# A change to a kernel

A Trainium2 kernel in raw Bass. Each change is traced through the code before it is run; then its result is given, and at the end why.

## The inputs

From the reference program:

~~~python
kernel_name = 'mk_gnn_preln_d4_gnn_r16_1fc772'
~~~

The reference program's inputs, by name, type and shape:

~~~text
x: float32 [6250, 128]
src: int32 [206250]
dst: int32 [206250]
edge_attr_64: float32 [206250, 64]
edge_type_8: int32 [206250]
edge_type_9: int32 [206250]
edge_weight: float32 [206250]
edge_weight1: float32 [206250, 1]
L0_gnn_weight: float32 [8, 128, 128]
L0_gnn_gate_weight: float32 [8, 128, 1]
L1_gnn_We1: float32 [64, 128]
L1_gnn_be1: float32 [128]
L1_gnn_We2: float32 [128, 128]
L1_gnn_be2: float32 [128]
L1_gnn_Wt: float32 [1, 128]
L1_gnn_bt: float32 [128]
L1_gnn_Wn1: float32 [256, 128]
L1_gnn_bn1: float32 [128]
L1_gnn_Wn2: float32 [128, 128]
L1_gnn_bn2: float32 [128]
L2_gnn_W_msg: float32 [128, 128]
L2_gnn_b_msg: float32 [128]
L2_gnn_edge_embed: float32 [9, 128]
L2_gnn_W_ih: float32 [384, 128]
L2_gnn_W_hh: float32 [384, 128]
L2_gnn_b_ih: float32 [384]
L2_gnn_b_hh: float32 [384]
L3_gnn_W1: float32 [128, 128]
L3_gnn_b1: float32 [128]
L3_gnn_W2: float32 [128, 128]
L3_gnn_b2: float32 [128]
L3_gnn_W3: float32 [128, 128]
L3_gnn_b3: float32 [128]
~~~

## The kernel

This version passes the check below. Parts that the changes do not touch are left out, as marked.

~~~python
import concourse.bass as bass
from concourse import mybir
from contextlib import ExitStack
F32 = mybir.dt.float32
I32 = mybir.dt.int32
ALU = mybir.AluOpType
ACT = mybir.ActivationFunctionType
AXX = mybir.AxisListType.X
P = 128
N = 6250
E = 206250
D = 128
NT = -(-N // P)
NP = NT * P
J = 4
CH = J * P
NB = 4
ROUNDS = -(-E // (CH * NB))
# ... lines 19 to 27 left out
EPS = 1e-5
# ... lines 29 to 32 left out
GW = NT * GD
# ... lines 34 to 36 left out
PW = NT * PAIR
# ... lines 38 to 50 left out
PIECES = 7
PT = NT // PIECES
NCH = 512
BF16 = mybir.dt.bfloat16
# ... lines 55 to 60 stand in the diff
        used = []
        def sem(stack, name):
# ... lines 63 to 73 left out
        x = sbuf(root, "x", [P, NT, D])
        type_mem = sbuf(root, "type_mem", [P, ACCW])
        typeT = type_mem[0:TP, :]
        ident = sbuf(root, "ident", [P, P])
        ident_b = sbuf(root, "ident_b", [P, P], BF16)
        mean = sbuf(root, "mean", [P, NT])
        ssq = sbuf(root, "ssq", [P, NT])
        var = sbuf(root, "var", [P, NT])
        std = sbuf(root, "std", [P, NT])
        rstd = sbuf(root, "rstd", [P, NT])
        dinv = sbuf(root, "dinv", [P, NT])
        square = sbuf(root, "square", [P, 2, PT, D])
        ones = sbuf(root, "ones", [P, P])
        h = sbuf(root, "h", [P, NT, D])
        parts_mem = sbuf(root, "parts", [P, 3 * NT * D // 2])
# ... lines 89 to 112 left out
        def piece(k):
            return slice(k * PT, (k + 1) * PT)
        def norm_vector(dve, s, h, extra_scale=None, between=lambda k: None):
            nc.vector.tensor_reduce(mean[:, :], x[:, :, :], AXX, ALU.add).then_inc(s["summed"], 1)
            dve.wait_ge(s["summed"], 1)
            nc.vector.tensor_scalar(mean[:, :], mean[:, :], 1.0 / D, None, ALU.mult).then_inc(s["mean"], 1)
            dve.wait_ge(s["mean"], 1)
            for k in range(PIECES):
                nc.vector.tensor_tensor(h[:, piece(k), :], x[:, piece(k), :],
                                        mean[:, piece(k)].unsqueeze(2).to_broadcast([P, PT, D]),
                                        ALU.subtract).then_inc(s["centered"], 1)
            for k in range(PIECES):
                dve.wait_ge(s["squared"], k + 1)
                nc.vector.tensor_reduce(ssq[:, piece(k)], square[:, k % 2, :, :], AXX, ALU.add).then_inc(s["reduced"], 1)
            dve.wait_ge(s["reduced"], PIECES)
            nc.vector.tensor_scalar(var[:, :], ssq[:, :], 1.0 / D, EPS, ALU.mult, ALU.add).then_inc(s["var"], 1)
            dve.wait_ge(s["std"], 1)
            nc.vector.reciprocal(rstd[:, :], std[:, :]).then_inc(s["rstd"], 1)
            dve.wait_ge(s["rstd"], 1)
            if extra_scale is not None:
                nc.vector.tensor_tensor(rstd[:, :], rstd[:, :], extra_scale[:, :], ALU.mult).then_inc(s["rstd"], 1)
                dve.wait_ge(s["rstd"], 2)
            for k in range(PIECES):
                dve.wait_ge(s["relu"], k + 1)
                nc.vector.tensor_tensor(h[:, piece(k), :], h[:, piece(k), :],
                                        rstd[:, piece(k)].unsqueeze(2).to_broadcast([P, PT, D]),
                                        ALU.mult).then_inc(s["h"], 1)
                between(k)
        def norm_scalar(act, s, h):
            for k in range(PIECES + 1):
                if k < PIECES:
                    act.wait_ge(s["centered"], k + 1)
                    if k >= 2:
                        act.wait_ge(s["reduced"], k - 1)
                    nc.scalar.activation(square[:, k % 2, :, :], h[:, piece(k), :], ACT.Square).then_inc(s["squared"], 1)
                if k >= 1:
                    act.wait_ge(s["squared"], k)
                    nc.scalar.activation(h[:, piece(k - 1), :], h[:, piece(k - 1), :], ACT.Relu).then_inc(s["relu"], 1)
            act.wait_ge(s["var"], 1)
            nc.scalar.activation(std[:, :], var[:, :], ACT.Sqrt).then_inc(s["std"], 1)
# ... lines 153 to 163 left out
        def more_windows_tensor(pe, s, q, span, rows, onehot, win, counts=None, onehot_b=None, drained=False):
# ... lines 165 to 183 left out
        def open_weighted_window(s, c, onehot, weight, columns):
            for j in range(J):
                last = nc.vector.tensor_scalar(onehot[:, j, :], columns, dst_rel[:, bass.ds(c * J + j, 1)],
                                               weight[:, bass.ds(c * J + j, 1)], ALU.is_equal, ALU.mult)
# ... lines 188 to 190 left out
        def add_window(at, win, counts):
            if counts:
                nc.vector.tensor_tensor(typeT[:, bass.ds(at, W)], typeT[:, bass.ds(at, W)],
                                        win[0:TP, W:2 * W], ALU.add)
            return nc.vector.tensor_tensor(acc[:, bass.ds(at, W)], acc[:, bass.ds(at, W)],
                                           win[:, 0:W], ALU.add)
        def close_window(dve, s, q, first, c, least, span, onehot, win, weight=None, counts=False, ahead=1):
# ... lines 198 to 200 left out
            with dve.If(span > W - 1):
                dve.reg_mov(first, least)
                with dve.Fori(1, (span >> 6) + 1) as w:
# ... lines 204 to 210 left out
                    dve.reg_add(first, first, W)
                    dve.sem_inc(s["x_onehot"], 1)
                    dve.wait_ge(s["x_window"], n + 1)
                    at = dve.snap(first, min_val=0, max_val=NP)
# ... lines 215 to 218 left out
        WINDOW_SEMS = ("onehot", "added", "window", "cleared", "chunk_done", "begun",
                       "x_onehot", "x_window", "x_made", "x_weighed", "x_added")
# ... lines 221 to 226 stand in the diff
        rows0_in = [root.enter_context(nc.semaphore(f"rows0_in{b}")) for b in range(2 * NB)]
        rows1_in = [root.enter_context(nc.semaphore(f"rows1_in{b}")) for b in range(2 * NB)]
        passes = []
        weights_in = [root.enter_context(nc.semaphore("weights_in"))]
# ... lines 231 to 234 left out
        def gathers():
            passes.append(len(passes) * 16 * J * ROUNDS)
# ... lines 237 to 245 left out
        with ExitStack() as l0:
# ... lines 247 to 258 left out
            record = sbuf(l0, "record", [1, ROUNDS, 3, GPR], I32)
            w0 = acc[:, 3 * COLS:3 * COLS + R * D]
            g0 = sbuf(l0, "g0", [P, R])
            with ExitStack() as st:
                dst_rows = type_mem[0:ROUNDS, 0:NB * CH].bitcast(I32)
                later = type_mem[0:ROUNDS, NB * CH:2 * NB * CH].bitcast(I32)
# ... lines 265 to 317 left out
                s_rows, s_cols, s_src, s_rel, s_x, s_w, s_last, s_next = (
                    sem(st, f"in_{n}") for n in ("rows", "cols", "src", "rel", "x", "w", "last", "next"))
                s_far, s_later, s_repeat = (sem(st, f"setup_{n}") for n in ("far", "later", "repeat"))
                s_ends, s_low, s_high, s_span, s_meta_out, s_meta_in, s_base_in, s_ready, s_id = (
                    sem(st, f"setup_{n}") for n in
                    ("ends", "low", "high", "span", "meta_out", "meta_in", "base_in", "ready", "id"))
                s_word, s_turned, s_rows_t, s_table, s_marks_out, s_below, s_round = (
                    sem(st, f"setup_{n}") for n in ("word", "turned", "rows_t", "table", "marks_out", "below", "round"))
                s_fall, s_sum, s_unsorted, s_last_of, s_cover, s_mark, s_window, s_mark_out, s_mark_in = (
                    sem(st, f"setup_{n}") for n in ("fall", "sum", "unsorted", "last_of", "cover", "mark", "window",
                                                    "mark_out", "mark_in"))
                s_more, s_gout, s_g_out, s_g_in, s_part, s_pair, s_flip, s_key = (
                    sem(st, f"setup_{n}") for n in ("more", "gout", "g_out", "g_in", "part", "pair", "flip", "key"))
# ... lines 331 to 335 left out
                norm0 = norm_sems(st, "n0")
# ... lines 337 to 342 left out
                def _(sp):
                    sp.dma_start(dst_cols[:, :], A["dst_cols"]).then_inc(s_cols, 16)
                    sp.dma_start(last_row, A["dst_cols"][P - 1:P, :].to_broadcast([P, COLS])).then_inc(s_last, 16)
                    sp.dma_start(src_idx[:, :], A["src_cols"]).then_inc(s_src, 16)
                    for k in range(MPT):
                        to = flat_marks[0:ROUNDS * MPR].rearrange("(r s c) -> r s c", s=MPT, c=NB * J)[:, k, :]
# ... lines 349 to 352 left out
                    at = BLOCKS * P * P * 2
                    sp.dma_start(flat_table[at:at + (MPT - 1) * step].rearrange("(s n) -> s n", n=step)[:, 0:2 * (P - MARK)],
# ... lines 355 to 366 stand in the diff
                        sp.dma_start(next_first[0:ROUNDS - 1, :],
                                     A["dst_rows"].rearrange("(p k) e -> p (k e)", k=NB)[1:ROUNDS, 0:1]).then_inc(s_next, 16)
# ... lines 369 to 373 left out
                    def store(first, end):
                        for t in range(first, end):
                            sp.wait_ge(s_out, t + 1)
# ... lines 377 to 386 stand in the diff
                                 .rearrange("(r k) -> r k", k=per)).then_inc(s_mark_in, 16)
# ... lines 388 to 411 stand in the diff
                        sp.wait_ge(s_store[k], 16 * len(range(k, NT, 3)))
                @block.scalar
                def _(act):
# ... lines 415 to 420 left out
                    for b in range(0, BLOCKS, 2):
                        n = min(2, BLOCKS - b)
                        act.wait_ge(s_turned, 2 * (b + n))
# ... lines 424 to 430 stand in the diff
                                act.wait_ge(s_T, t + 1)
                                if t >= 2:
                                    act.wait_ge(s_prod, t - 1)
                                nc.scalar.activation(hT[:, t % 2, :], pT[:, t % 2, 0:P], ACT.Copy).then_inc(s_hT, 1)
                            if 1 <= t <= NT:
# ... lines 436 to 441 left out
                            if t >= 2:
# ... lines 443 to 447 left out
                                for r in range(R // 2, R):
                                    last = nc.scalar.activation(out[u % 3][:, r, :],
                                                                pW[:, 2 * (u % 2) + 1, (r - R // 2) * D:(r - R // 2 + 1) * D],
                                                                ACT.Copy, scale=gate[:, u % 2, r:r + 1])
                                last.then_inc(s_out_b, 1)
                    def flip(m):
                        ks = range(2 * m, min(2 * m + 2, PCOLS))
                        act.wait_ge(s_flip, m + 1)
                        nc.scalar.activation(
# ... lines 457 to 470 stand in the diff
                @block.tensor
                def _(pe):
# ... lines 473 to 481 left out
                    def turn(t):
                        if t % PT == 0:
                            pe.wait_ge(norm0["h"], t // PT + 1)
# ... lines 485 to 498 left out
                    def step(first, end):
                        for t in range(first, end):
                            if t < NT:
                                turn(t)
                            if t >= 1:
                                product(t - 1)
# ... lines 505 to 508 left out
                    def flip(m):
# ... lines 510 to 515 left out
                        for w, source in enumerate((pair_lo, pair_hi)):
                            for n, k in enumerate(ks):
                                at = (w * len(ks) + n) * P
                                last = nc.tensor.matmul(pS[:, m % 2, at:at + P], source[:, k, :],
# ... lines 520 to 547 stand in the diff
                    pool.memset(far_marks[:, :], 2 * NP).then_inc(s_far, 1)
                    pool.memset(no_edges[:, :], 0).then_inc(s_far, 1)
# ... lines 550 to 593 left out
                def _(dve):
# ... lines 595 to 597 left out
                    nc.vector.scalar_tensor_tensor(rest_dst[:, 0:COLS], a_bit, -1.0 / (2 * P), dst_cols[:, :],
                                                   ALU.mult, ALU.add).then_inc(s_word, 1)
# ... lines 600 to 604 left out
                    nc.vector.tensor_tensor(rest_hi[:, :], a_tile, a_bit, ALU.add).then_inc(s_word, 1)
                    dve.wait_ge(s_word, 5)
                    dve.wait_ge(s_id, 7)
                    nc.vector.scalar_tensor_tensor(packed[:, 0:COLS], a_low, 1.0, rest_hi[:, :],
                                                   ALU.mult, ALU.add).then_inc(s_word, 1)
                    def pairs(n):
                        return pair_at[:, :].unsqueeze(2).to_broadcast([P, PCOLS, n])
                    dve.wait_ge(s_last, 16)
                    nc.vector.tensor_tensor(below, last_row[:, NB * J - 1:COLS:NB * J].unsqueeze(1).to_broadcast([P, PCOLS, ROUNDS]),
                                            pairs(ROUNDS), ALU.is_lt).then_inc(s_below, 1)
                    dve.wait_ge(s_below, 1)
                    with nc.allow_low_precision(reason="a count of rounds, at most 101"):
                        nc.vector.tensor_reduce(round_of[:, :], below, AXX, ALU.add).then_inc(s_round, 1)
                    def gates(first, end):
                        for t in range(first, end):
                            if t >= 3:
                                dve.wait_ge(s_store[t % 3], 16 * (t // 3))
                            dve.wait_ge(s_gate, t + 1)
                            dve.wait_ge(s_prod, t + 1)
# ... lines 624 to 644 stand in the diff
                    dve.wait_ge(s_fall, 3)
# ... lines 646 to 655 stand in the diff
                                                   ALU.mult, ALU.add).then_inc(s_mark, 1)
                    dve.wait_ge(s_sum, 1)
                    nc.vector.tensor_reduce(unsorted[:, 0:1], pS[:, 1, 0:2], AXX, ALU.max).then_inc(s_unsorted, 1)
# ... lines 659 to 661 left out
                    nc.vector.tensor_scalar(unsorted[:, 1:2], unsorted[:, 0:1], float(MARKS), None, ALU.mult).then_inc(s_unsorted, 1)
# ... lines 663 to 666 left out
                    nc.vector.tensor_scalar(start[:, 1, :], start[:, 0, :], MPT - 1, None, ALU.bitwise_and).then_inc(s_below, 1)
                    nc.vector.tensor_scalar(start[:, 2, :], start[:, 0, :], 2, None, ALU.logical_shift_right).then_inc(s_below, 1)
# ... lines 669 to 700 stand in the diff
                        low_ks = low_of[:, i % 2, 0:len(ks), :]
                        dve.wait_ge(s_edges[i], 16 * len(ks))
                        nc.vector.tensor_scalar(low_ks, edges_of[:, both_ks, :, 0], 2 * P - 1, None,
                                                ALU.bitwise_and).then_inc(s_part, 1)
                        dve.wait_ge(s_part, i + 1)
                        nc.vector.tensor_tensor(pair_hi[:, both_ks, :], edges_of[:, both_ks, :, 0], low_ks,
                                                ALU.subtract).then_inc(s_pair, 1)
                        for n, k in enumerate(ks):
                            nc.vector.scalar_tensor_tensor(pair_lo[:, k, :], edges_of[:, k, :, 1], pair_at[:, k:k + 1],
# ... lines 710 to 738 stand in the diff
                    nc.vector.tensor_copy(marks_int[:, :], marks_row[:, :]).then_inc(s_more, 1)
                    dve.wait_ge(s_more, 2)
                    nc.vector.tensor_reduce(most[:, :], widths[:, :].rearrange("r (q j) -> r q j", j=PPG), AXX, ALU.max).then_inc(s_more, 1)
# ... lines 742 to 744 left out
                    nc.vector.tensor_scalar(tiles_of[:, 1, :], marks_int[:, PPG:per + 1:PPG], float(COLS - 1), 1.0,
                                            ALU.min, ALU.add).then_inc(s_more, 1)
# ... lines 747 to 749 left out
                    nc.vector.tensor_scalar(unsorted[:, 1:2], unsorted[:, 0:1], float(COLS), None, ALU.mult).then_inc(s_unsorted, 1)
                    dve.wait_ge(s_more, 8)
                    nc.vector.tensor_tensor(tiles_of[:, 1, :], tiles_of[:, 1, :], most[:, :], ALU.mult).then_inc(s_more, 1)
                    dve.wait_ge(s_more, 9)
                    dve.wait_ge(s_unsorted, 4)
                    nc.vector.tensor_scalar(gout[:, 1, :], tiles_of[:, 1, :], unsorted[0:GROUNDS, 1:2], None, ALU.max).then_inc(s_gout, 1)
# ... lines 756 to 768 stand in the diff
                u = {"iota": psum(st, f"{tag}_iota"),
                     "lo_hot": lend(depth * PPC * P // 2, BF16).rearrange("p (k j c) -> p k j c", k=depth, c=P),
                     "rest_lo_hot": lend(PPG * P // 2, BF16).rearrange("p (j c) -> p j c", c=P)}
                spare = square[:, :, :, :].rearrange("p a t d -> p (a t d)")
# ... lines 773 to 785 left out
            def make_pairs(dve, s, n, half, at, u):
                dve.wait_ge(s["taken"], n * 2 + 2)
                nc.vector.tensor_tensor(u["lo_hot"][:, half, :, :], u["iota"][:, 0:P].unsqueeze(1).to_broadcast([P, PPC, P]),
                                        key_both[:, 0, bass.ds(at, PPC)].unsqueeze(2).to_broadcast([P, PPC, P]), ALU.is_equal)
                nc.vector.tensor_tensor(u["hi_hot"][:, half, :, :], u["iota"][:, P:P + PW].unsqueeze(1).to_broadcast([P, PPC, PW]),
                                        key_both[:, 1, bass.ds(at, PPC)].unsqueeze(2).to_broadcast([P, PPC, PW]),
                                        ALU.is_equal).then_inc(s["made"], 1)
            def make_rest(dve, s, r, t, o, k, more_tiles, u):
                with dve.If(more_tiles > 0):
                    dve.load([t], record[0:1, bass.ds(o, 1), 0:1, k:k + 1].rearrange("a b c d -> a (b c d)"))
                    with dve.Fori(0, more_tiles):
# ... lines 797 to 801 left out
                        nc.vector.tensor_scalar(u["key"][:, 1:1 + PPG], iota_pair[:, :], u["key"][:, 0:1],
                                                rest_lo[:, bass.ds(tile, 1)], ALU.is_equal, ALU.mult).then_inc(s["y_keyed"], 1)
# ... lines 804 to 838 left out
            with ExitStack() as st:
# ... lines 840 to 883 left out
                def _(pe):
# ... lines 885 to 890 left out
                    def one_round(half, o, before, groups):
                        more_tiles, _, span = load_record(pe, regs, o, groups)
                        for b in range(NB):
# ... lines 894 to 903 left out
                            more_windows_tensor(pe, s, q, span[b], *sources, drained=True)
# ... lines 905 to 910 left out
                def _(dve):
                    q = dve.alloc_register("e0_dve_q")
                    first = dve.alloc_register("e0_dve_first")
# ... lines 914 to 929 left out
                    def one_round(o, groups, opened=NB, paired=NB):
                        more_tiles, least, span = load_record(dve, regs, o, groups)
# ... lines 932 to 978 left out
            with ExitStack() as st:
# ... lines 980 to 994 left out
                def _(sp):
# ... lines 996 to 998 left out
                    def store(h_at, cols, groups):
                        sp.wait_ge(s["split"], groups)
                        for k in range(2):
                            sp.dma_start(A["counts"][bass.ds(h_at + (k + 1) * HALVES, 1), :, :]
                                         .rearrange("a p (t d) -> (a p) t d", d=HALF)[:, :, 0:cols],
                                         digits[k][:, :, 0:cols]).then_inc(s["stored"], 16)
# ... lines 1005 to 1029 left out
                def _(dve):
# ... lines 1031 to 1035 left out
                    nc.vector.tensor_reduce(flag[:, :], pF[0:1, 0:P], AXX, ALU.max).then_inc(s["flag"], 1)
# ... lines 1037 to 1075 left out
        with ExitStack() as st:
# ... lines 1077 to 1082 left out
            s_w, s_T, s_relu, s_x, s_U, s_hT, s_prod, s_out, s_store, s_xh, s_w2 = (
                sem(st, f"n1_{n}") for n in ("w", "T", "sum_relu", "x", "U", "hT", "prod", "out", "store", "xh", "w2"))
# ... lines 1085 to 1087 left out
            def _(sp):
# ... lines 1089 to 1094 left out
                sp.dma_start(bn1_row[:, :], A["bn1"].unsqueeze(0).to_broadcast([P, D])).then_inc(s_w, 16)
                sp.dma_start(bn2_row[:, 0:D], A["bn2"].unsqueeze(0).to_broadcast([TP, D])).then_inc(s_w, 16)
                with nc.allow_non_contiguous_dma(reason="four columns of biases, once"):
                    for k, name in enumerate(("be1", "be2", "wt", "bt")):
                        sp.dma_start(cols1[:, k:k + 1], A[name].unsqueeze(1)).then_inc(s_w2, 16)
# ... lines 1100 to 1150 left out
            def _(dve):
                for q in range(QUADS):
                    tiles = slice(quad(q)[0], quad(q)[-1] + 1)
                    dve.wait_ge(s_relu, q + 1)
                    nc.vector.tensor_tensor(x[:, tiles, :], x[:, tiles, :], relu_sum[:, q % 2, 0:len(quad(q)), :],
                                            ALU.add).then_inc(s_x, 1)
# ... lines 1157 to 1159 left out
                nc.vector.tensor_tensor(x[:, :, :], x[:, :, :], h[:, :, :], ALU.add).then_inc(s_xh, 1)
                dve.wait_ge(s_xh, 1)
                for q in range(QUADS):
# ... lines 1163 to 1165 left out
                    nc.vector.tensor_tensor(h[:, tiles, :], pO[:, q % 2, 0:n * D].rearrange("p (t d) -> p t d", d=D),
                                            bn1_row[:, :].unsqueeze(1).to_broadcast([P, n, D]),
                                            ALU.add).then_inc(s_out, 1)
        with ExitStack() as st:
# ... lines 1170 to 1218 left out
            def _(sp):
                def load(half, r):
# ... lines 1221 to 1223 left out
                    sp.dma_start(time_in[:, half, :, :].rearrange("p b e -> p (b e)"),
                                 A["time_rows"].rearrange("(r b) e -> r (b e)", b=NB)[bass.ds(r, 1), :]
                                 .to_broadcast([P, NB * CH])).then_inc(times_in[half], 16)
# ... lines 1227 to 1234 left out
                sp.dma_start(meta[:, :, :], A["meta"].unsqueeze(0)).then_inc(s["meta_in"], 16)
# ... lines 1236 to 1307 left out
            def _(act):
                def step(c, b, edge):
                    if live(c - MSG, edge):
                        act.wait_ge(s["z"], c - MSG + 1)
                        nc.scalar.activation(msg[:, (b - MSG) % NB, :, :].rearrange("p j d -> p (j d)"),
                                             z[:, (b - MSG) % 2, :], ACT.Relu).then_inc(s["msg"], 1)
                    if live(c, edge):
                        at, count = loaded_of(c, b)
                        if b % NB == 0:
                            act.wait_ge(times_in[at], count)
                        if not edge or c >= NB:
                            act.wait_ge(s["ef"], c - NB + 1)
                        nc.scalar.activation(tw[:, b % NB, :], time_in[:, at, b % NB, :], ACT.Sigmoid,
                                             bias=cols1[:, 3:4], scale=cols1[:, 2:3]).then_inc(s["tw"], 1)
                        act.wait_ge(s["p1"], c + 1)
                        if not edge or c >= NB:
                            act.wait_ge(s["p2"], c - NB + 1)
                        nc.scalar.activation(hid[:, b % NB, :], p1[:, b % 2, :], ACT.Relu,
                                             bias=cols1[:, 0:1]).then_inc(s["hid"], 1)
                run_steps(act, step)
            @block.vector
            def _(dve):
                q = dve.alloc_register("e1_dve_q")
                first = dve.alloc_register("e1_dve_first")
# ... lines 1332 to 1344 left out
                def step(c, b, edge):
                    if live(c - Z, edge):
# ... lines 1347 to 1352 left out
                        nc.vector.tensor_tensor(z[:, k, :], p3[:, (b - 1) % 2, :],
                                                rows[:, slot, :, :].rearrange("p j d -> p (j d)"),
                                                ALU.add).then_inc(s["z"], 1)
                    if live(c - EF, edge):
# ... lines 1357 to 1359 left out
                        nc.vector.scalar_tensor_tensor(ef[:, k, :], p2[:, (b - 1) % 2, :], cols1[:, 1:2], tw[:, k, :],
                                                       ALU.add, ALU.mult).then_inc(s["ef"], 1)
# ... lines 1362 to 1368 left out
                    if live(c - ADD, edge):
                        least, span = (v[held_at(c, b, edge, ADD)] for v in m)
# ... lines 1371 to 1377 left out
        with ExitStack() as st:
            gap = sbuf(st, "n2_gap", [P, 3, 3, D])
            pO = psum(st, "p2O", [P, 4, BANK])
            s_ones, s_O, s_x, s_sum, s_centered, s_squared, s_ssq, s_var, s_std, s_rstd, s_h = (
                sem(st, f"n2_{n}") for n in ("ones", "O", "x", "sum", "centered", "squared", "ssq", "var", "std", "rstd", "h"))
# ... lines 1383 to 1406 left out
            def _(dve):
                for u in range(THIRDS + 3):
                    if u < THIRDS:
# ... lines 1410 to 1413 left out
                        nc.vector.tensor_tensor(of(x, u), of(x, u), got[:, :, 0:D], ALU.add).then_inc(s_x, 1)
# ... lines 1415 to 1451 left out
            def _(act):
                def part(k, w, source):
# ... lines 1454 to 1546 left out
        def load_counts(sp, s, loaded, ring, digit_ring, last=None):
# ... lines 1548 to 1607 left out
        with ExitStack() as l2:
            parts = left_parts
            with ExitStack() as st:
# ... lines 1611 to 1688 left out
                    def step(c, k, tiles, before):
                        if before:
                            u = c - 1
                            width = before * P
                            act.wait_ge(s["MT"], u + 1)
                            nc.scalar.activation(mT[:, 0:width], pM[:, 0:width], ACT.Copy)
                            nc.scalar.activation(hT[:, 0:width], pT[:, 0:width], ACT.Copy).then_inc(s["mh"], 1)
                            act.wait_ge(s["rz_in"], u + 1)
                            nc.scalar.activation(rz[:, 0:before, :], rz[:, 0:before, :], ACT.Sigmoid).then_inc(s["rz"], 1)
                            act.wait_ge(s["pre"], u + 1)
                            nc.scalar.activation(new[:, 0:before, :], pre[:, 0:before, :], ACT.Tanh).then_inc(s["new"], 1)
                            act.wait_ge(s["x"], u + 1)
                            act.wait_ge(s["centered"], u + 1)
                            nc.scalar.activation(square[:, 0, 0:before, :], h[:, bass.ds(u * 4, before), :],
                                                 ACT.Square).then_inc(s["squared"], 1)
                        if tiles:
                            act.wait_ge(s["used"], c * PIECES + 2 * PIECES)
                            nc.scalar.activation(agg[:, k, 0:tiles * P], sums[:, k, 0:tiles * P],
                                                 ACT.Copy).then_inc(s["out"], 1)
                    run_chunks(step)(act)
                @block.vector
                def _(dve):
# ... lines 1711 to 1714 left out
                    def step(c, k, tiles, before):
                        if before:
                            gru(c - 1, before)
                        if tiles:
                            nc.vector.tensor_copy(held[:, k, 0:tiles, :],
                                                  h[:, bass.ds(c * 4, tiles), :]).then_inc(s["held"], 1)
                        if before:
                            center(c - 1, before)
                    def center(u, before):
                        at = bass.ds(u * 4, before)
                        dve.wait_ge(s["x"], u + 1)
                        nc.vector.tensor_reduce(mean[:, at], x[:, at, :], AXX, ALU.add).then_inc(s["summed"], 1)
                        dve.wait_ge(s["summed"], u + 1)
                        nc.vector.scalar_tensor_tensor(h[:, at, :], mean[:, at].unsqueeze(2).to_broadcast([P, before, D]),
                                                       -1.0 / D, x[:, at, :], ALU.mult, ALU.add).then_inc(s["centered"], 1)
                        dve.wait_ge(s["squared"], u + 1)
                        nc.vector.tensor_reduce(ssq[:, at], square[:, 0, 0:before, :], AXX, ALU.add).then_inc(s["ssq"], 1)
# ... lines 1732 to 1764 left out
        with ExitStack() as st:
# ... lines 1766 to 1816 left out
                    def step(c, half, tiles, before):
                        k = (half + conv) % 2
                        if not before:
                            if conv == 0:
                                product(pe, s, above, counts_loaded[conv], ring, digit_ring, parts[0], sums, c, k, tiles, True,
                                        (s_part[2], [j + 1 for j in range(PIECES)]))
                                pe.wait_ge(weights_in[0], w_base + 32 * CONVS)
                            else:
                                chunks = [(j * PT + PT - 1) // (NCH // P) + 1 for j in range(PIECES)]
                                product(pe, s, above, counts_loaded[conv], ring, digit_ring, parts[conv % 2], sums, c, k, tiles,
                                        True, (of_conv[conv - 1]["part"], [3 * n for n in chunks]),
                                        lambda: last_output(conv - 1))
                        elif tiles:
                            product(pe, s, above, counts_loaded[conv], ring, digit_ring, parts[conv % 2], sums, c, k, tiles, True)
                            output(conv, c, k, before)
                        elif conv == CONVS - 1:
                            last_output(conv)
# ... lines 1834 to 1837 left out
            def _(act):
# ... lines 1839 to 1851 left out
                def convolution(conv):
                    s, then = of_conv[conv], parts[(conv + 1) % 2]
                    def step(c, half, tiles, before):
                        k = (half + conv) % 2
                        if before:
                            u = c - 1
                            act.wait_ge(s["y"], u + 1)
                            if conv < CONVS - 1:
                                for i in range(before):
                                    last = nc.scalar.activation(y[:, i, :], y[:, i, :], ACT.Relu,
                                                                scale=dinv[:, bass.ds(u * 4 + i, 1)])
                                last.then_inc(s["h"], 1)
                                act.wait_ge(s["h"], u + 1)
                                split_scalar(act, s, then, y[:, 0:before, :], u * 4, before, u, gap[:, 0:before, :])
                                act.wait_ge(s["part"], 3 * u + 3)
                        if tiles:
                            act.wait_ge(s["used"], c * PIECES + 2 * PIECES)
                            nc.scalar.activation(agg[:, k, 0:tiles * P], sums[:, k, 0:tiles * P],
                                                 ACT.Copy).then_inc(s["out"], 1)
# ... lines 1871 to 1969 left out
~~~

## The check

Each version is built for the chip and then run in the instruction-level simulator with its race detector on. The run must end, and the outputs must be finite and agree with the reference within bounds. A version can fail by a data race, a semaphore race, a deadlock, NaN or inf, wrong values, a read of memory that it has not written, or a refusal by the build. The simulator fills memory that was never written with NaN and refuses most reads of bytes that still belong to an earlier tile. The race detector takes semaphore waits and drains, with what follows from them, as order. Queue order serves between TensorE's matmuls and transposes, except in the row-tile case below; on another engine it does not order a compute instruction's write after an earlier compute instruction's read, whatever the distance. It also counts as data races, when nothing orders them, two engines on one PSUM bank and 32-partition quadrant, reads included; two matmuls from different row tiles of one tiling mode into one bank and quadrant; and two Pool instructions in which different Q7 cores both read or both write the same 16 partitions, the cores being counted from each operand's start partition. A wait on an engine's compute instruction covers its earlier compute instructions. Most reads of SBUF or PSUM bytes last written under another tensor's name are refused, padding included.

## Change 1, to the kernel above

~~~diff
--- before.py
+++ after.py
@@ -55,6 +55,7 @@
 F16 = mybir.dt.float16
 BANK = 512
 LIMIT = 256
+EVEN = ROUNDS // 16 * 16
 def bass_gnn(nc, A):
     root = ExitStack()
     with root:
@@ -221,6 +222,8 @@
         BATCH = 4
         batches = [range(i, min(i + BATCH, PCOLS)) for i in range(0, PCOLS, BATCH)]
         FLIPS = -(-PCOLS // 2)
+        FLIP_AT = (27, 30, 31, 32, 33, 34, 35, 36, 37, 38, 39, 41, 42, 44)
+        halves = (slice(0, 2 * PT), slice(2 * PT, NT))
         s_marks_in = root.enter_context(nc.semaphore("pair_marks_in"))
         pair_edges_in = [root.enter_context(nc.semaphore(f"pair_edges_in{i}")) for i in range(len(batches))]
         rows_in = [root.enter_context(nc.semaphore(f"rows_in{b}")) for b in range(NB)]
@@ -355,12 +358,15 @@
                                  no_edges[:, :].bitcast(BF16)).then_inc(s_table, 16)
                     sp.dma_start(flat_marks[ROUNDS * MPR:ROUNDS * MPR + MPR].unsqueeze(0),
                                  far_marks[:, :].bitcast(F32)).then_inc(s_marks_out, 16)
-                    sp.dma_start(dst_rows, A["dst_rows"].rearrange("(p k) e -> p (k e)", k=NB)).then_inc(s_rows, 16)
+                    by_round = A["dst_rows"].rearrange("(p k) e -> p (k e)", k=NB)
+                    for part in (slice(0, EVEN), slice(EVEN, ROUNDS)):
+                        sp.dma_start(dst_rows[part, :], by_round[part, :]).then_inc(s_rows, 16)
                     flat_dst = A["dst_rows"].rearrange("c e -> (c e)")
                     span = NB * CH
                     full = (E - LIMIT) // span
-                    sp.dma_start(later[0:full, :], flat_dst[LIMIT:LIMIT + full * span]
-                                 .rearrange("(p e) -> p e", e=span)).then_inc(s_later, 16)
+                    by_later = flat_dst[LIMIT:LIMIT + full * span].rearrange("(p e) -> p e", e=span)
+                    for part in (slice(0, EVEN), slice(EVEN, full)):
+                        sp.dma_start(later[part, :], by_later[part, :]).then_inc(s_later, 16)
                     sp.dma_start(later[full:full + 1, 0:E - LIMIT - full * span],
                                  flat_dst[LIMIT + full * span:E].unsqueeze(0)).then_inc(s_later, 16)
                     with nc.allow_non_contiguous_dma(reason="the first node of each round, once"):
@@ -377,10 +383,10 @@
                             sp.wait_ge(s_out_b, t + 1)
                             sp.dma_start(A["table0"][t * P * R:(t + 1) * P * R, :].rearrange("(p r) d -> p (r d)", r=R),
                                          out[t % 3].rearrange("p r d -> p (r d)")).then_inc(s_store[t % 3], 16)
-                    store(0, 11)
+                    store(0, 22)
                     sp.wait_ge(s_mark_t, 1)
                     sp.dma_start(flat_pairs[0:PSPAN].rearrange("(k p) -> k p", p=P), mark_t[:, :]).then_inc(s_mark_out, 16)
-                    store(11, 13)
+                    store(22, 24)
                     sp.wait_ge(s_mark_out, 16)
                     per = PPG * GPR
                     sp.dma_start(marks_row[:, 0:per], flat_pairs[0:GROUNDS * per]
@@ -388,24 +394,24 @@
                     with nc.allow_non_contiguous_dma(reason="the first pair of each next round, once"):
                         sp.dma_start(marks_row[:, per:per + 1], flat_pairs[per:per + GROUNDS * per]
                                      .rearrange("(r k) -> r k", k=per)[:, 0:1]).then_inc(s_mark_in, 16)
-                    store(13, 20)
+                    store(24, 27)
                     sp.wait_ge(s_span, 1)
                     sp.dma_start(A["meta"].rearrange("(r b) k -> r (b k)", b=NB),
                                  low[:, :, :].rearrange("r b k -> r (b k)")).then_inc(s_meta_out, 16)
-                    store(20, 22)
+                    store(27, 29)
                     sp.wait_ge(s_meta_out, 16)
                     sp.dma_start(record[:, :, 2, :], A["meta"].rearrange("(r b) k -> r (b k)", b=NB)
                                  .unsqueeze(0)).then_inc(s_meta_in, 16)
                     sp.wait_ge(norm0["reduced"], PIECES)
                     sp.dma_start(both, A["meta"].unsqueeze(0).to_broadcast([P, NC, 2])).then_inc(s_base_in, 16)
-                    store(22, 38)
+                    store(29, 40)
                     sp.wait_ge(s_gout, 2)
                     sp.dma_start(A["groups"].rearrange("(r a) b -> r a b", a=2), gout[:, :, :]).then_inc(s_g_out, 16)
-                    store(38, 40)
+                    store(40, 42)
                     sp.wait_ge(s_g_out, 16)
                     sp.dma_start(record[:, 0:GROUNDS, 0:2, :], A["groups"].rearrange("(r a) b -> r a b", a=2)
                                  .unsqueeze(0)).then_inc(s_g_in, 16)
-                    store(40, NT)
+                    store(42, NT)
                     sp.wait_ge(s_g_in, 16)
                     sp.wait_ge(s_meta_in, 16)
                     for k in range(3):
@@ -424,7 +430,14 @@
                         nc.scalar.activation(rows_t[:, b:b + n, :, :].rearrange("p b e w -> p b w e"),
                                              pS[:, b // 2 % 2, 0:n * 2 * P].rearrange("p (b w e) -> p b w e", b=n, w=2),
                                              ACT.Copy).then_inc(s_rows_t, 1)
-                    norm_scalar(act, norm0, h)
+                    def squares(k):
+                        act.wait_ge(norm0["centered"], k + 1)
+                        if k >= 2:
+                            act.wait_ge(norm0["reduced"], k - 1)
+                        nc.scalar.activation(square[:, k % 2, :, :], h[:, piece(k), :], ACT.Square).then_inc(norm0["squared"], 1)
+                    def root(i):
+                        act.wait_ge(norm0["var"], i + 1)
+                        nc.scalar.activation(std[:, halves[i]], var[:, halves[i]], ACT.Sqrt).then_inc(norm0["std"], 1)
                     def step(first, end):
                         for t in range(first, end):
                             if t < NT:
@@ -457,14 +470,23 @@
                             key_both[:, :, ks[0] * P:(ks[-1] + 1) * P],
                             pS[:, m % 2, 0:2 * len(ks) * P].rearrange("p (w e) -> p w e", w=2),
                             ACT.Copy).then_inc(s_key, 1)
-                    step(0, 11)
+                    squares(0)
+                    squares(1)
+                    root(0)
+                    step(0, 2)
+                    for k in range(2, PIECES):
+                        squares(k)
+                        step(k, k + 1)
+                    step(PIECES, 10)
+                    root(1)
+                    step(10, 21)
                     act.wait_ge(s_mark_turned, 1)
                     nc.scalar.activation(mark_t[:, :], pS[0:PCOLS, 0, 0:P], ACT.Copy).then_inc(s_mark_t, 1)
-                    step(11, 22)
+                    step(21, 27)
                     for m in range(FLIPS):
-                        step(22 + 2 * m, 24 + 2 * m)
+                        step(FLIP_AT[m], FLIP_AT[m + 1])
                         flip(m)
-                    step(22 + 2 * FLIPS, NT + 2)
+                    step(FLIP_AT[FLIPS], NT + 2)
                     act.wait_ge(s_key, FLIPS)
                     act.wait_ge(s_x, 16)
                     act.wait_ge(s_w, 48)
@@ -520,28 +542,27 @@
                                                         ident_b[:, :], start=True, stop=True)
                         last.then_inc(s_flip, 1)
                     pe.wait_ge(s_w, 48)
-                    step(0, 8)
+                    step(0, 18)
                     pe.wait_ge(s_rows_t, -(-BLOCKS // 2))
                     pe.wait_ge(s_fall, 4)
                     nc.tensor.matmul(pS[:, 1, 0:2], ones[:, :], fall[:, :], start=True, stop=True).then_inc(s_sum, 1)
-                    step(8, 11)
+                    step(18, 21)
                     pe.wait_ge(s_mark, 1)
                     nc.tensor.transpose(pS[0:PCOLS, 0, 0:P], mark[:, :], ident[:, :]).then_inc(s_mark_turned, 1)
-                    step(11, 13)
+                    step(21, 23)
                     pe.wait_ge(s_id, 16)
                     pe.wait_ge(s_mark_t, 1)
                     last_rows(0)
                     pe.wait_ge(s_unsorted, 1)
                     last_rows(1)
-                    step(13, 17)
+                    step(23, 27)
                     for n in range(2, 4):
                         pe.wait_ge(s_cover, n - 1)
                         last_rows(n)
-                    step(17, 22)
                     for m in range(FLIPS):
-                        step(22 + 2 * m, 24 + 2 * m)
+                        step(FLIP_AT[m], FLIP_AT[m + 1])
                         flip(m)
-                    step(22 + 2 * FLIPS, NT + 1)
+                    step(FLIP_AT[FLIPS], NT + 1)
                 @block.gpsimd
                 def _(pool):
                     pool.memset(later, 2 * NP).then_inc(s_far, 1)
@@ -624,21 +645,60 @@
                             nc.vector.tensor_tensor(
                                 out[t % 3][:, 0:R // 2, :], pW[:, 2 * (t % 2), :].rearrange("p (r d) -> p r d", d=D),
                                 gate[:, t % 2, 0:R // 2].unsqueeze(2).to_broadcast([P, R // 2, D]), ALU.mult).then_inc(s_out, 1)
-                    def behind_norm(k):
-                        if k == 4:
-                            gates(0, 1)
-                        if k == 6:
-                            gates(1, 4)
+                    def center(k):
+                        nc.vector.tensor_reduce(mean[:, piece(k)], x[:, piece(k), :], AXX, ALU.add).then_inc(norm0["summed"], 1)
+                        dve.wait_ge(norm0["summed"], k + 1)
+                        nc.vector.scalar_tensor_tensor(h[:, piece(k), :], mean[:, piece(k)].unsqueeze(2).to_broadcast([P, PT, D]),
+                                                       -1.0 / D, x[:, piece(k), :], ALU.mult, ALU.add).then_inc(norm0["centered"], 1)
+                    def reduce(first, end):
+                        for k in range(first, end):
+                            dve.wait_ge(norm0["squared"], k + 1)
+                            nc.vector.tensor_reduce(ssq[:, piece(k)], square[:, k % 2, :, :], AXX, ALU.add).then_inc(norm0["reduced"], 1)
+                    def variance(i, reduced):
+                        dve.wait_ge(norm0["reduced"], reduced)
+                        nc.vector.tensor_scalar(var[:, halves[i]], ssq[:, halves[i]], 1.0 / D, EPS, ALU.mult, ALU.add).then_inc(norm0["var"], 1)
+                    def factor(i):
+                        dve.wait_ge(norm0["std"], i + 1)
+                        nc.vector.reciprocal(rstd[:, halves[i]], std[:, halves[i]]).then_inc(norm0["rstd"], 1)
+                        dve.wait_ge(norm0["rstd"], i + 1)
+                    def scale(first, end):
+                        for k in range(first, end):
+                            nc.vector.scalar_tensor_tensor(h[:, piece(k), :], h[:, piece(k), :], 0.0,
+                                                           rstd[:, piece(k)].unsqueeze(2).to_broadcast([P, PT, D]),
+                                                           ALU.max, ALU.mult).then_inc(norm0["h"], 1)
                     dve.wait_ge(s_x, 16)
-                    norm_vector(dve, norm0, h, between=behind_norm)
-                    dve.wait_ge(s_rows, 16)
+                    center(0)
+                    center(1)
+                    reduce(0, 2)
+                    variance(0, 2)
+                    factor(0)
+                    scale(0, 2)
+                    for k in range(2, PIECES):
+                        center(k)
+                        gates(k - 2, k - 1)
+                    gates(5, 6)
+                    reduce(2, 4)
+                    gates(6, 7)
+                    reduce(4, 6)
+                    gates(7, 9)
+                    reduce(6, 7)
+                    variance(1, PIECES)
+                    gates(9, 10)
+                    factor(1)
+                    scale(2, 3)
+                    gates(10, 11)
+                    scale(3, 5)
+                    gates(11, 12)
+                    scale(5, 7)
+                    gates(12, 14)
+                    dve.wait_ge(s_rows, 32)
                     dve.wait_ge(s_turned, 2 * BLOCKS)
                     by_chunk = dst_rows.rearrange("r (b e) -> r b e", e=CH)
                     nc.vector.tensor_tensor(falls, dst_rows[:, 0:NB * CH - 1], dst_rows[:, 1:NB * CH], ALU.is_gt).then_inc(s_fall, 1)
-                    gates(4, 5)
+                    gates(14, 15)
                     dve.wait_ge(s_fall, 1)
                     nc.vector.tensor_reduce(fall[0:ROUNDS, 0:1], falls, AXX, ALU.max).then_inc(s_fall, 1)
-                    gates(5, 7)
+                    gates(15, 17)
                     dve.wait_ge(s_next, 16)
                     nc.vector.tensor_tensor(fall[0:ROUNDS - 1, 1:2], dst_rows[0:ROUNDS - 1, NB * CH - 1:NB * CH],
                                             next_first[0:ROUNDS - 1, :], ALU.is_gt).then_inc(s_fall, 1)
@@ -646,10 +706,10 @@
                     dve.sem_inc(s_fall, 1)
                     dve.wait_ge(s_marks_in, 16 * PCOLS)
                     nc.vector.tensor_tensor(behind, marks, pairs(MPR), ALU.is_lt).then_inc(s_below, 1)
-                    gates(7, 9)
+                    gates(17, 18)
                     dve.wait_ge(s_below, 2)
                     nc.vector.tensor_reduce(in_round[:, :], behind, AXX, ALU.add).then_inc(s_below, 1)
-                    gates(9, 10)
+                    gates(18, 20)
                     dve.wait_ge(s_below, 3)
                     dve.wait_ge(s_round, 1)
                     nc.vector.scalar_tensor_tensor(mark[:, :], round_of[:, :], float(MPR), in_round[:, :],
@@ -669,32 +729,29 @@
                     dve.wait_ge(s_below, 6)
                     nc.vector.scalar_tensor_tensor(window[:, :], start[:, 1, :], float(TABLE), start[:, 2, :],
                                                    ALU.mult, ALU.add).then_inc(s_window, 1)
-                    gates(10, 12)
-                    dve.wait_ge(s_later, 32)
+                    gates(20, 22)
+                    dve.wait_ge(s_later, 48)
                     nc.vector.memset(over[:, :], 0.0).then_inc(s_repeat, 1)
                     nc.vector.tensor_tensor(repeats, dst_rows, later, ALU.is_ge).then_inc(s_repeat, 1)
-                    gates(12, 14)
+                    gates(22, 23)
                     dve.wait_ge(s_repeat, 2)
                     nc.vector.tensor_reduce(over[0:ROUNDS, :], repeats, AXX, ALU.max).then_inc(s_repeat, 1)
-                    gates(14, 15)
+                    gates(23, 24)
                     def cover(n):
                         end = min((n + 1) * BANK, COLS - 1)
                         dve.wait_ge(s_last_of, n + 1)
                         nc.vector.tensor_tensor(uncovered[:, n * BANK + 1:end + 1], pS[:, n % 2, 0:end - n * BANK],
                                                 rest_dst[:, n * BANK + 1:end + 1], ALU.is_ge).then_inc(s_cover, 1)
-                    cover(0)
-                    cover(1)
-                    gates(15, 16)
                     nc.vector.tensor_reduce(low[:, :, 0], by_chunk, AXX, ALU.min).then_inc(s_low, 1)
-                    gates(16, 18)
-                    cover(2)
-                    cover(3)
-                    gates(18, 19)
+                    gates(24, 25)
                     nc.vector.tensor_reduce(high[:, :], by_chunk, AXX, ALU.max).then_inc(s_high, 1)
                     dve.wait_ge(s_low, 1)
                     dve.wait_ge(s_high, 1)
                     nc.vector.tensor_tensor(low[:, :, 1], high[:, :], low[:, :, 0], ALU.subtract).then_inc(s_span, 1)
-                    gates(19, 21)
+                    gates(25, 26)
+                    cover(0)
+                    cover(1)
+                    gates(26, 27)
                     def keys(i):
                         ks = batches[i]
                         both_ks = slice(ks[0], ks[-1] + 1)
@@ -710,29 +767,34 @@
                                                            low_ks[:, n, :], ALU.is_equal, ALU.mult).then_inc(s_pair, 1)
                     dve.wait_ge(s_repeat, 3)
                     keys(0)
-                    gates(21, 23)
+                    gates(27, 28)
+                    cover(2)
+                    cover(3)
+                    gates(28, 29)
+                    keys(1)
+                    gates(29, 30)
                     dve.wait_ge(s_cover, 4)
                     dve.wait_ge(s_unsorted, 3)
                     nc.vector.scalar_tensor_tensor(rest_lo[:, 1:COLS], uncovered[:, 1:COLS], unsorted[:, 0:1],
                                                    a_low[:, 1:COLS], ALU.max, ALU.mult).then_inc(s_ready, 1)
                     nc.vector.tensor_scalar(rest_lo[:, 0:1], a_low[:, 0:1], unsorted[:, 0:1], None, ALU.mult).then_inc(s_ready, 1)
-                    gates(23, 25)
-                    keys(1)
-                    gates(25, 27)
+                    gates(30, 31)
+                    keys(2)
+                    gates(31, 32)
                     dve.wait_ge(s_base_in, 16)
                     nc.vector.tensor_tensor(dst_rel[:, :].rearrange("p (c j) -> p c j", j=J),
                                             dst_cols[:, :].rearrange("p (c j) -> p c j", j=J),
                                             both[:, :, 0:1].to_broadcast([P, NC, J]),
                                             ALU.subtract).then_inc(s_ready, 1)
-                    gates(27, 29)
-                    keys(2)
-                    gates(29, 31)
+                    gates(32, 33)
+                    keys(3)
+                    gates(33, 34)
                     dve.wait_ge(s_rel, 16)
                     nc.vector.scalar_tensor_tensor(idx8[:, :], src_idx[:, :], float(R), rel,
                                                    ALU.mult, ALU.add).then_inc(s_ready, 1)
-                    gates(31, 33)
-                    keys(3)
-                    gates(33, 35)
+                    gates(34, 36)
+                    keys(4)
+                    gates(36, 38)
                     per = PPG * GPR
                     dve.wait_ge(s_mark_in, 32)
                     nc.vector.tensor_tensor(widths[:, :], marks_row[:, 1:per + 1], marks_row[:, 0:per], ALU.subtract).then_inc(s_more, 1)
@@ -756,13 +818,11 @@
                     nc.vector.tensor_scalar(unsorted[:, 0:1], unsorted[:, 0:1], -1.0, 1.0, ALU.mult, ALU.add).then_inc(s_unsorted, 1)
                     dve.wait_ge(s_unsorted, 5)
                     nc.vector.tensor_scalar(gout[:, 0, :], tiles_of[:, 0, :], unsorted[0:GROUNDS, 0:1], None, ALU.mult).then_inc(s_gout, 1)
-                    gates(35, 37)
-                    keys(4)
-                    gates(37, 41)
+                    gates(38, 39)
                     keys(5)
-                    gates(41, 45)
+                    gates(39, 41)
                     keys(6)
-                    gates(45, NT)
+                    gates(41, NT)
                     dve.wait_ge(s_ready, 4)
                     dve.wait_ge(s_gout, 2)
             def pair_tiles(st, tag, depth, lend):
~~~

### Trace

1. The diff, hunk by hunk.
 - Constants: `EVEN = ROUNDS // 16 * 16`, `FLIP_AT` (14 entries) and `halves` (tiles 0:14 and 14:49).
 - SP loads: `dst_rows` and `later` are split at row `EVEN`, touching `s_rows` and `s_later`.
 - SP stores: the tile ranges around the marks, meta and groups DMAs move, touching `out[t % 3]` and `s_store`.
 - ACT: `norm_scalar` is replaced by `squares(k)` and `root(i)` woven between `step` calls, touching `square`, `std`, `hT`, `centered`, `reduced`, `squared`, `var` and `std`.
 - ACT and PE: the `step` ranges and the flip loops follow `FLIP_AT`, touching `pS` and `s_flip`/`s_key`.
 - DVE: `norm_vector` becomes `center`, `reduce`, `variance`, `factor` and `scale`, woven with `gates`. The waits on `s_rows` and `s_later` become 32 and 48.
 - DVE: the later `cover`, `keys` and `gates` calls are reordered.

2. Constants. E = 206250 and CH * NB = 2048 give ROUNDS = 101 and EVEN = 96. `full` = (206250 - 256) // 2048 = 100. `dst_rows` is loaded as rows 0:96 and 96:101, and `later` as rows 0:96, 96:100 and then row 100. Do the counts match? Two DMAs give `s_rows` 32; three give `s_later` 48. The printed waits are 32 and 48, which are the full totals, so neither can pass early. The rows covered are the same as before.

3. `FLIP_AT` needs FLIPS + 1 entries. The calls `keys(0)` to `keys(6)` mean seven batches of four, so PCOLS is 25 to 28. The line that defines PCOLS is left out. With FLIPS = 13, indices 0 to 13 exist and the last is 44. PE ends with `step(44, 50)` and ACT with `step(44, 51)`. The values join without gap: ACT has 0-2, 2..6 singly, 7-10, 10-21, 21-27, then 27 onward.

4. Arithmetic of the new norm. `mean` now holds a sum; `center` computes sum * (-1/128) + x, which is the centred value. `scale` computes max(h, 0) * rstd, the Relu followed by the positive factor. The operands are fp32 SBUF tensors starting at partition 0, broadcast along the free dimension, so no VectorE rule on PSUM inputs or start quadrants is met.

5. First trips of the norm. DVE runs `center(0)`, `center(1)` and raises `centered` to 2. ACT runs `squares(0)` and `squares(1)` with no `reduced` wait, so `squared` = 2. DVE `reduce(0, 2)` raises `reduced` to 2, and `variance(0, 2)` raises `var` to 1. ACT `root(0)` raises `std` to 1; DVE `factor(0)` and `scale(0, 2)` raise `h` to 2. Could the in-place write of `h` race with the square's read? `dve.wait_ge(norm0["squared"], k + 1)` in `reduce` precedes it for both pieces. This part is ordered and advances.

6. The middle trips on ACT. After `step(0, 2)` comes `for k in range(2, PIECES): squares(k); step(k, k + 1)`. In `squares`, `if k >= 2: act.wait_ge(norm0["reduced"], k - 1)`:
 - k = 2 waits for `reduced` >= 1, already 2, and `step(2, 3)` can follow.
 - k = 3 waits for >= 2, already met, and `step(3, 4)` can follow.
 - k = 4 waits for >= 3. Only `reduce(2, ...)` on DVE can supply the third increment.

 Question: does DVE reach that reduction without needing anything that ACT issues after `squares(4)`?

7. DVE after `scale(0, 2)` runs `center(k)` and `gates(k - 2, k - 1)` for k = 2..6, hence tiles 0, 1, 2, 3, 4. It then runs `gates(5, 6)`, and only after that `reduce(2, 4)`. Each tile t waits with `dve.wait_ge(s_gate, t + 1)` and `dve.wait_ge(s_prod, t + 1)`.

8. What supplies them? ACT's step has `if t < NT:` making `hT` for tile t, then `if 1 <= t <= NT:`, whose body is left out but whose bounds are those of tile t - 1, and then `if t >= 2:` for the second half of the output of tile t - 2. On that reading the gate of tile 3 is made in ACT's step 4. After steps 0 to 3 `s_gate` is 3, so DVE stops at tile 3, which asks for 4. Step 4 stands behind `squares(4)`.

9. Does this rest on the left-out gate body? Suppose the gate were made earlier. `gates(5, 6)` still asks for `s_prod` >= 6, the product of tile 5. PE's product uses `hT[:, t % 2, :]`, which ACT writes for tile 5 only in step 5, also behind `squares(4)`. PE's `product` body is left out, but its input is that copy. The printed counts block by tile 5 at the latest.

10. The cycle is therefore: ACT at `squares(4)` waits for `reduced` 3; DVE issues that reduction only after `gates(5, 6)`; those gates need ACT's steps 4, 5 and 6. Each queue runs in order: the Trainium skill's PSUM page says ScalarE and VectorE queues are strict FIFO. Could another increment reach `reduced`? The only printed increment on `norm0` is in `reduce`, whose first call gave 2. Could slow or fast engines change it? The counts do not depend on time.

11. The other queues at that point. PE has `h` = 2, which admits tiles 0 to 13, so it can turn ahead only as far as ACT frees its slots. SP waits in `store(0, 22)` for `s_out` of tile 3. Neither raises `reduced` or `s_gate`, so neither opens the cycle.

12. Remaining places, briefly. `root(1)` on ACT before `step(10, 21)` needs `var` 2, for which DVE first needs `gates(7, 9)`; ACT's steps up to 9 provide tile 8, so that spot alone would close. `low_of[:, i % 2]` reuse is covered by the `s_part` wait of the batch between. SP's marks DMA moves behind `store(0, 22)`, DVE's `gates(20, 22)` supplies tile 21 and ACT's copy of the marks precedes step 21; the mark is ready after `gates(18, 20)`.

13. Weighing. No certain race or wrong value is met in the first trips, and the arithmetic of the norm is right. The circular wait between ACT's `squares(4)` and DVE's `gates(3, 4)` holds on every schedule and comes before any output is complete. The forecast is a deadlock.

Verdict before the run: it deadlocks (chance of passing: 4 in 100).

### Result

The version deadlocked.

~~~text
DeadlockException: Deadlock detected!
simulate(): machine quiescent with 12 timeline(s) still parked — deadlock:
  Core 0: DVE waits for ACT, ACT waits for DVE.
  The program has branches, so an instruction said to be still to come may never run.
  Core 0: DVE is stuck at I-1763 (EventSemaphore, just before kernel.py:645): n0_gate (Sem188) is 3 and must be >= 4. ACT I-312 (Activation, kernel.py:454) would add 1, but comes 4 instructions after I-305, where ACT is stuck; 45 more instructions would add to it.
  Core 0: ACT is stuck at I-305 (Activation, kernel.py:437): n0_reduced (Sem177) is 2 and must be >= 3. DVE I-1777 (TensorReduce, kernel.py:656) would add 1, but comes 8 instructions after I-1763, where DVE is stuck; 4 more instructions would add to it.
  Core 0: PL is stuck at I-1630 (RegisterMove, just before kernel.py:610): setup_window (Sem162) is 0 and must be >= 1. DVE I-1881 (TensorScalarPtr, kernel.py:730) would add 1, but comes 64 instructions after I-1763, where DVE is stuck.
  Core 0: SP is stuck at I-81 (DMACopy, kernel.py:384): n0_out_b (Sem191) is 2 and must be >= 3. ACT I-318 (Activation, kernel.py:462) would add 1, but comes 9 instructions after I-305, where ACT is stuck; 46 more instructions would add to it.
  Core 0: PE is stuck at I-1058 (Matmult, kernel.py:509): n0_gate (Sem188) is 3 and must be >= 4. ACT I-312 (Activation
~~~

## Trying a fix

Steps 6 to 10 found this cycle. ACT I-305 is `squares(4)`, with `n0_reduced` 2 of 3; DVE I-1763 is `gates(3, 4)`, with `n0_gate` 3 of 4. Each missing increment stands behind the other engine's wait, so `reduce(2, 3)` must precede `gates(3, 4)`, and likewise for the later pieces.

~~~diff
--- before.py
+++ after.py
@@ -677,10 +677,6 @@
                         center(k)
                         gates(k - 2, k - 1)
-                    gates(5, 6)
-                    reduce(2, 4)
-                    gates(6, 7)
-                    reduce(4, 6)
-                    gates(7, 9)
-                    reduce(6, 7)
+                        reduce(k, k + 1)
+                    gates(5, 9)
                     variance(1, PIECES)
                     gates(9, 10)
~~~

`reduce(k, k + 1)` needs `squares(k)`, which stands after ACT's step k - 1 and asks only for centred piece k and the reduction of piece k - 2. The preceding gates need no later step, so pieces 2 to 6 advance and `reduced` still totals 7. `variance(1, PIECES)` stays before `gates(9, 10)`, as `root(1)` requires. The printed cover, key and flip order also closes. Left-out slot waits and a race hidden behind the deadlock remain the risk. Chance of passing: 82 in 100.

The patched version passed the check.

The run confirms that reducing each piece inside the centring loop opens the cycle and that the later schedule closes; the patched version was not run on a chip. The patch cures the fault and leaves ACT's order alone. "and likewise for the later pieces" is too wide: `squares(6)` needs only five reductions, so those of pieces 5 and 6 need no earlier place. Their spread among the gates up to tile 8 is given up.

## Why change 1 failed

The deciding rule comes from the code's wait counts: two in-order queues stop for good when each waits for an increment that the other has still to issue. Before the change, `norm_vector` issued every reduction before its first `gates` call, and `norm_scalar` finished before ACT's first step.

The counts do not depend on timing, and the Trainium skill's page on debugging hangs names an unsatisfiable set of semaphore waits as a cause of hangs, so a chip would hang too (not run).

The trace in hindsight. Steps 6 to 10 decided it. Step 11 is false in "SP waits in `store(0, 22)` for `s_out` of tile 3": `n0_out_b` is 2 and must be >= 3, so SP waits on `s_out_b` for tile 2, whose second half is made in ACT's step 4. Step 10 is too wide in "The only printed increment on `norm0` is in `reduce`": `center`, `squares`, `variance` and others increment other semaphores of `norm0`, and only for `norm0["reduced"]` does it hold. Step 8 rested on a left-out gate body; the message settles it with `n0_gate` at 3 and the next increment behind I-305. Step 3's "With FLIPS = 13" was not derived from PCOLS, since 25 to 28 also allows 14; but 14 would index past the 14 entries of `FLIP_AT` while the kernel is being built, and this version was built and run, so 13 stands. It has no bearing here.

To carry over. When work that frees a buffer's slots is interleaved with other work on in-order queues, write out the queues and check at each wait that the partner can reach the needed increment without waiting, directly or through another queue, for anything that this queue issues after that wait.
